# A change to a kernel

A Trainium2 kernel in raw Bass. Each change is traced through the code before it is run; then its result is given, and at the end why.

## The inputs

From the reference program:

~~~python
kernel_name = 'mk_seq_postln_d1_jaxref_r4_5a2d15'
_drawn_inputs = setup_inputs
def setup_inputs(seed: int=0):
    np.random.seed(seed)
    _w = jnp.asarray
    def _L0_attn_setup():
        import jax, jax.numpy as jnp
        import numpy as np
        DIM = 256
        HEADS = 16
        HEAD_DIM = DIM // HEADS
        B, N = (2, 512)
        SCALE = 1.0 / np.float32(np.sqrt(DIM))
        def _split_heads(t):
            b, n, _ = t.shape
            return jnp.moveaxis(t.reshape(b, n, HEADS, HEAD_DIM), 2, 0)
        key = jax.random.key(seed)
        ks = jax.random.split(key, 9)
        s = 0.02
        return {'x': jax.random.normal(ks[0], (B, N, DIM), dtype=jnp.float32), 'Wq': jax.random.normal(ks[1], (DIM, DIM), dtype=jnp.float32) * s, 'bq': jax.random.normal(ks[2], (DIM,), dtype=jnp.float32) * s, 'Wk': jax.random.normal(ks[3], (DIM, DIM), dtype=jnp.float32) * s, 'bk': jax.random.normal(ks[4], (DIM,), dtype=jnp.float32) * s, 'Wv': jax.random.normal(ks[5], (DIM, DIM), dtype=jnp.float32) * s, 'bv': jax.random.normal(ks[6], (DIM,), dtype=jnp.float32) * s, 'Wo': jax.random.normal(ks[7], (DIM, DIM), dtype=jnp.float32) * s, 'bo': jax.random.normal(ks[8], (DIM,), dtype=jnp.float32) * s}
    _L0_attn_in = _L0_attn_setup()
    def _L0_ffn_setup():
        import jax, jax.numpy as jnp
        import numpy as np
        DIM = 256
        HIDDEN = 768
        SCALE = 1.0 / 127.0
        def _dequant(w_int, dtype):
            return w_int.astype(dtype) * jnp.asarray(SCALE, dtype)
        key = jax.random.key(seed)
        k_x, k_g, k_u, k_d = jax.random.split(key, 4)
        x = jax.random.normal(k_x, (4, 512, DIM), dtype=jnp.float32)
        w_gate = jax.random.randint(k_g, (HIDDEN, DIM), -127, 128, dtype=jnp.int32)
        w_up = jax.random.randint(k_u, (HIDDEN, DIM), -127, 128, dtype=jnp.int32)
        w_down = jax.random.randint(k_d, (DIM, HIDDEN), -127, 128, dtype=jnp.int32)
        return {'x': x, 'w_gate': w_gate, 'w_up': w_up, 'w_down': w_down}
    _L0_ffn_in = _L0_ffn_setup()
    _d = {'L0_attn_x': _L0_attn_in['x'], 'L0_attn_Wq': _L0_attn_in['Wq'], 'L0_attn_bq': _L0_attn_in['bq'], 'L0_attn_Wk': _L0_attn_in['Wk'], 'L0_attn_bk': _L0_attn_in['bk'], 'L0_attn_Wv': _L0_attn_in['Wv'], 'L0_attn_bv': _L0_attn_in['bv'], 'L0_attn_Wo': _L0_attn_in['Wo'], 'L0_attn_bo': _L0_attn_in['bo'], 'L0_ffn_w_gate': _L0_ffn_in['w_gate'], 'L0_ffn_w_up': _L0_ffn_in['w_up'], 'L0_ffn_w_down': _L0_ffn_in['w_down']}
    _x0 = _d['L0_attn_x']
    _d['L0_attn_x'] = jax.random.normal(jax.random.fold_in(jax.random.key(seed), 1), (16, 1024, 256), dtype=_x0.dtype)
    del _x0
    return _d
def setup_inputs(seed=0):
    import zlib
    import numpy as np
    out = dict(_drawn_inputs(seed))
    spreads = {}
    factors = {'L0_attn_Wq': 8.0,
     'L0_attn_bq': 8.0,
     'L0_attn_Wk': 8.0,
     'L0_attn_bk': 8.0,
     'L0_attn_Wv': 8.0,
     'L0_attn_bv': 6.011,
     'L0_attn_Wo': 5.493}
    for name, (base, spread) in spreads.items():
        noise = np.random.default_rng([zlib.crc32(name.encode()), seed]).standard_normal(out[name].shape)
        drawn = base * np.exp(spread * noise) if base else spread * noise
        out[name] = jnp.asarray(drawn.astype(out[name].dtype))
    for name, factor in factors.items():
        out[name] = (out[name] * factor).astype(out[name].dtype)
    return out
~~~

## The kernel

This version passes the check below. Parts that the changes do not touch are left out, as marked.

~~~python
from contextlib import ExitStack
import concourse.bass as bass
from concourse import mybir
F32 = mybir.dt.float32
F16 = mybir.dt.float16
BF16 = mybir.dt.bfloat16
I32 = mybir.dt.int32
ALU = mybir.AluOpType
ACT = mybir.ActivationFunctionType
AX_X = mybir.AxisListType.X
RMAX = bass.bass_isa.ReduceOp.max
P = 128
BATCHES = 16
TOKENS = 1024
DIM = 256
HIDDEN = 768
HEADS = 16
HEAD_DIM = DIM // HEADS
TILES = TOKENS // P
CHUNKS = DIM // P
HCHUNKS = HIDDEN // P
HALF = 512
HALVES = TOKENS // HALF
TPH = TILES // HALVES
GROUP = 4
GROUPS = HEADS // GROUP
CHEADS = P // HEAD_DIM
VW = 2 * HEAD_DIM
VPAIR = 3 * HEAD_DIM
PAIR_HEADS = HEADS // 2
BLOCKS = HALF // VW
EPS = 1e-5
SCORE_SCALE = 1.0 / 16.0
SCORE_BOUND = 70.0
V_BOUND = 2.0 ** 16
NORM_MARGIN = 1.02
NORM_LIMIT = (SCORE_BOUND / SCORE_SCALE) ** 2
W_SCALE = 1.0 / 127.0
W_EXACT = 256.0
H_SCALE = 2.0 ** 14 / (2.0 * 256.0 * 256.0)
Q_PARTS = (0, 0, 1)
K_PARTS = (0, 1, 0)
PARTS = 2
PAIRS = GROUP // 2
ROW_TILE = 64
TOP = 2.0 ** 13
SHIFT_UNIT = 2.0 ** 15
S, U, BIAS, ESC, LIMIT, WIDE_V = 0, 1, 2, 6, 7, 8
ROWS = len(Q_PARTS) * HEAD_DIM
SHIFT_ROWS = 3
STACK = ROWS + SHIFT_ROWS
STEPS = GROUPS * HALVES * TILES
UNITS = 2 * STEPS
SEGMENTS = GROUPS * HALVES
PER_GROUP = HALVES * TILES
QK = 8
RINGS = 3
COST = {"xT": (4, 109), "x1T": (4, 109), "qk": (2, 868), "norm": (1, 216), "v": (4, 434), "out": (4, 434),
        "gate": (4, 216), "up": (4, 216), "down": (24, 108)}
PRE, POST = ("xT", "qk", "norm", "v"), ("out", "x1T", "gate", "up", "down")
def some(kind, *js):
    return [(kind, j) for j in js]
def gate_up(*gs):
    return [(kind, g) for g in gs for kind in ("gate", "up")]
def with_norms(gs, norms):
    return [item for g, j in zip(gs, norms) for item in gate_up(g) + some("norm", j)]
FULL = (some("xT", 0, 1, 2, 3) + some("qk", 0, 1, 2, 3) + some("out", 0, 1, 2, 3) + some("qk", 4, 5)
        + some("x1T", 0, 1) + some("qk", 6) + some("x1T", 2, 3) + some("qk", 7) + gate_up(0)
        + with_norms((1, 2, 3, 4, 5, 6, 7, 8), range(QK)) + gate_up(9, 10, 11) + some("v", 0)
        + some("down", 0, 1) + some("v", 1) + some("down", 2, 3) + some("v", 2, 3))
ONLY_POST = [item for item in FULL if item[0] in POST]
FIRST = (some("xT", 0, 1, 2, 3) + some("qk", *range(QK)) + some("norm", *range(QK)) + some("v", 0, 1, 2, 3))
ONLY_PRE = FIRST
def base(b):
    return len(FIRST) if isinstance(b, int) and b == 0 else len(FIRST) + len(ONLY_PRE) + len(FULL) * (b - 1)
PREPARE = 8
XMAX, SCALE = 33, 39
DECIDE, RELOAD = 48, 50
ESC_LOAD = 52
class Plan:
    def __init__(self, items, prepares):
        self.items = items
        total = sum(COST[kind][0] * COST[kind][1] for kind, _ in items)
        self.pieces = [[] for _ in range(STEPS)]
        self.starts, self.ends = [], []
        at = 0
        for n, (kind, _) in enumerate(items):
            count, cost = COST[kind]
            steps = [min(STEPS - 1, (at + cost * i + cost // 2) * STEPS // total) for i in range(count)]
            at += count * cost
            self.starts.append(steps[0])
            self.ends.append(steps[-1])
            for k in sorted(set(steps)):
                self.pieces[k].append((n, steps.index(k), count - steps[::-1].index(k)))
        self.unstarted = {p: sum(s < p for s in self.starts) for p in prepares}
        dve, act, pool = [], [], []
        left = list(prepares)
        at = 0.0
        for n, (kind, j) in enumerate(items):
            while left and self.ends[n] >= left[0]:
                at = max(at, left[0] + 1.0)
                dve.append((at, "shift", left.pop(0) // PER_GROUP, 0))
            at = max(at, self.ends[n] + (1.6 if kind in ("qk", "gate") else 1.0))
            dve.append((at, kind, j, n))
            if kind in ("qk", "gate"):
                act.append((self.ends[n] + 1.0, kind, j, n))
            if kind == "qk":
                pool.append((at + 0.1, kind, j, n))
            elif kind == "up":
                act.append((at + 0.5, kind, j, n))
                pool.append((at + 1.0, kind, j, n))
            elif kind in ("out", "down"):
                pool.append((at, kind, j, n))
                dve.append((at + 0.9, "x1" if kind == "out" else "y", j, 0))
        dve += [(p + 1.0, "shift", p // PER_GROUP, 0) for p in left]
        for s in range(SEGMENTS):
            dve += [(TILES * s + 0.55, "take", s - 1, 0), (TILES * s + 1.3, "scale", s - 1, 0)]
        order = lambda entry: entry[0]
        self.dve, self.pool = sorted(dve, key=order), sorted(pool, key=order)
        self.act = [[[(kind, j, n) for t, kind, j, n in sorted(act, key=order) if int(2 * t) == 2 * k + h]
                     for h in range(2)] for k in range(STEPS + 8)]
    def place(self, kind, j):
        return self.items.index((kind, j))
PREPARES = [PER_GROUP * g + PREPARE for g in range(GROUPS)]
FULL_PLAN, PRE_PLAN, POST_PLAN = Plan(FULL, PREPARES), Plan(ONLY_PRE, PREPARES), Plan(ONLY_POST, PREPARES[:-1])
LOADS = 4 * len(Q_PARTS)
SHIFT_LOADS = 2 * SHIFT_ROWS
GEN_FILL = GROUP * TILES * HALVES + 1
GEN_FREE = GROUP * TILES * HALVES + 2
def build(nc, x, Wq, bq, Wk, bk, Wv, bv, Wo, bo, w_gate, w_up, w_down, out):
    ctx = ExitStack()
    with ctx:
        def sb(name, shape, dt=F32):
            return ctx.enter_context(nc.sbuf_tensor(name, shape, dt))
        def sem(name):
            return ctx.enter_context(nc.semaphore(name))
# ... lines 137 to 142 left out
        xT = sb("xT", [P, CHUNKS, TOKENS])
        parts = sb("parts", [P, 2, PARTS, TOKENS], F16)
        bv_wide = sb("bv_wide", [P, DIM])
        squares = sb("squares", [P, 4, TOKENS], BF16)
# ... lines 147 to 152 left out
        h32 = sb("h32", [P, 2, HALF])
# ... lines 154 to 161 left out
        bv_col = sb("bv_col", [P, CHUNKS])
        bo_all = sb("bo_all", [P, DIM])
        ident = sb("ident", [P, P])
        blocks = sb("blocks", [P, P], BF16)
        norms = sb("norms", [P, QK])
        norm2 = sb("norm2", [P, 2])
        norm2_safe = sb("norm2_safe", [P, 2])
        norm2_all = sb("norm2_all", [P, 2])
# ... lines 170 to 205 left out
        H = HCHUNKS * HALF
        hT = [[ffn16[:, (2 * s + i) * H:(2 * s + i + 1) * H].rearrange("p (c n) -> p c n", c=HCHUNKS)
               for i in range(2)] for s in range(HALVES)]
        X1 = CHUNKS * TOKENS
        x1T = [ffn16[:, 4 * H + i * X1:4 * H + (i + 1) * X1].rearrange("p (c n) -> p c n", c=CHUNKS)
               for i in range(2)]
        in_block = flipped[:, :, :].rearrange("p f (k e) -> p f k e", e=VW)
        scaled_block = scaled[:, :, :].rearrange("p f (k e) -> p f k e", e=VW)
        psum = ctx.enter_context(nc.psum_tensor("psum", [P, 8, HALF], F32))
        bank = [psum[:, i, :] for i in range(8)]
        scores = [psum[:, 2 * s:2 * s + 2, :] for s in range(2)]
        ACC, RING = 4, 5
        parts_dram = nc.dram_tensor("parts_dram", (BATCHES, 4, PARTS, P, TOKENS), F16, kind="Internal").ap()
# ... lines 219 to 224 left out
        consts_ready = sem("consts_ready")
# ... lines 226 to 228 left out
        ring_fill, ring_free = sem("ring_fill"), sem("ring_free")
        hi_ready, squares_ready = sem("hi_ready"), sem("squares_ready")
        parts_stored = [sem("parts_stored0"), sem("parts_stored1")]
        stack_loaded = [sem("stack_loaded0"), sem("stack_loaded1")]
        norm2_ready, norm2_reduced, flag_ready = sem("norm2_ready"), sem("norm2_reduced"), sem("flag_ready")
# ... lines 234 to 237 left out
        tanh_ready, h_hi_ready, h_lo_ready = sem("tanh_ready"), sem("h_hi_ready"), sem("h_lo_ready")
# ... lines 239 to 244 left out
        def _(sp):
# ... lines 246 to 255 left out
            def store_parts(n, idx):
                sp.wait_ge(squares_ready, QK * n + 2 * idx + 2)
                sp.dma_start(parts_dram[n, idx].rearrange("j p n -> p j n"), parts[:, idx % 2, :, :]
                             ).then_inc(parts_stored[idx % 2], 16)
            def load_stack(b, g):
                slot, c, odd = g % 2, g // 2, g % 2
                for t, (stack, which) in enumerate(((qstack, Q_PARTS), (kstack, K_PARTS))):
                    src = parts_dram[b, 2 * t + c]
                    for half in range(2):
                        at = ROW_TILE * half
                        for r, part in enumerate(which):
                            sp.dma_start(stack[at + r * HEAD_DIM:at + (r + 1) * HEAD_DIM, slot, :, :],
                                         src[part].rearrange("(h d) n -> d h n", d=HEAD_DIM)[:, odd + 2 * half::4, :]
                                         ).then_inc(stack_loaded[slot], 16)
            def load_shift(b, g):
                sp.wait_ge(shift_ready, GROUPS * b + g + 1)
                n = PAIRS * TILES
                for half in range(2):
                    for r in range(SHIFT_ROWS):
                        at = ROW_TILE * half + ROWS + r
                        sp.dma_start(kstack[at:at + 1, g % 2, :, :].rearrange("o h (t n) -> o (h t) n", t=TILES),
                                     shift_parts[n * half:n * (half + 1), r, :]).then_inc(shift_loaded, 16)
            def store_result(b):
                for s in range(2):
                    sp.wait_ge(y_ready, 4 * b + 2 * (s + 1))
                    sp.dma_start(out_v[b][:, TPH * s:TPH * (s + 1), :], x_res[:, TPH * s:TPH * (s + 1), :]
                                 ).then_inc(out_stored, 16)
            sp.wait_ge(ring_free, 4)
            sp.dma_start(x_pre[:, :, :], x_v[1]).then_inc(x_pre_loaded, 16)
            for idx in range(4):
# ... lines 286 to 290 left out
            def batch(b, first, last, ahead=2):
                if not first:
                    sp.wait_ge(scores_ready, UNITS * b)
                load_stack(b, 1)
                if not last:
                    sp.wait_ge(ring_free, base(b) + 4)
                    sp.dma_start(x_pre[:, :, :], x_v[ahead:BATCHES][b]).then_inc(x_pre_loaded, 16)
                load_shift(b, 1)
                sp.wait_ge(scores_ready, UNITS * b + 2 * PER_GROUP)
                load_stack(b, 2)
                if not last:
                    store_parts(b + 1, 0)
                    store_parts(b + 1, 1)
                load_shift(b, 2)
                sp.wait_ge(scores_ready, UNITS * b + 4 * PER_GROUP)
                load_stack(b, 3)
                load_shift(b, 3)
                if not last:
                    store_parts(b + 1, 2)
                    store_parts(b + 1, 3)
                    sp.wait_ge(scores_ready, UNITS * b + 6 * PER_GROUP)
                    for s in range(2):
                        sp.wait_ge(parts_stored[s], 32 * (b + 2))
                    load_stack(b + 1, 0)
                    load_shift(b + 1, 0)
                if first:
                    sp.dma_start(x_res[:, :, :], x_v[0]).then_inc(x_res_loaded, 16)
                else:
                    store_result(b - 1)
                    sp.wait_ge(out_stored, 32 * b)
                    sp.dma_start(x_res[:, :, :], x_v[1:BATCHES][b - 1]).then_inc(x_res_loaded, 16)
# ... lines 322 to 329 left out
        def _(pool):
            step = 0
            def then(ins):
                nonlocal step
                step += 1
                ins.then_inc(pool_step, 1)
                pool.wait_ge(pool_step, step)
            then(nc.gpsimd.memset(ident[:, :], 0.0))
            nc.gpsimd.affine_select(out=ident[:, :], in_=ident[:, :], compare_op=ALU.not_equal, fill=1.0, base=0,
                                    pattern=[[-1, P]], channel_multiplier=1).then_inc(consts_ready, 1)
            then(nc.gpsimd.memset(blocks[:, :], 1.0))
            blk = blocks[:, :].rearrange("p (h d) -> p h d", d=HEAD_DIM)
            then(nc.gpsimd.affine_select(out=blk, in_=blk, compare_op=ALU.is_ge, fill=0.0, base=0,
                                         pattern=[[-HEAD_DIM, CHEADS], [0, HEAD_DIM]], channel_multiplier=1))
            nc.gpsimd.affine_select(out=blk, in_=blk, compare_op=ALU.is_ge, fill=0.0, base=HEAD_DIM - 1,
                                    pattern=[[HEAD_DIM, CHEADS], [0, HEAD_DIM]], channel_multiplier=-1
                                    ).then_inc(consts_ready, 1)
            nc.gpsimd.memset(v[:, :, :, :, HEAD_DIM:2 * HEAD_DIM].rearrange("p s t r d -> p (s t r) d"), 1.0).then_inc(consts_ready, 1)
            then(nc.gpsimd.memset(minus_half[:, :], -0.5))
            then(nc.gpsimd.memset(margin[:, :], NORM_MARGIN))
            pool.wait_ge(bounds_ready, 1)
            nc.gpsimd.partition_all_reduce(bounds_all[:, :], bounds[:, :], P, RMAX).then_inc(bounds_reduced, 1)
            def reduce_xmax(n):
                pool.wait_ge(xmax_ready, n + 1)
                nc.gpsimd.tensor_tensor(xmax_safe[:, :], xmax[:, :], margin[:, 0:1], ALU.mult)
                pool.drain()
                nc.gpsimd.partition_all_reduce(xmax_all[:, :], xmax_safe[:, :], P, RMAX).then_inc(xmax_reduced, 1)
            def square(j, n, start):
                idx, hf = j // 2, j % 2
                cols = slice(hf * HALF, (hf + 1) * HALF)
                pool.wait_ge(ring_free, start + n + 1)
                nc.gpsimd.tensor_tensor(squares[:, idx, cols], parts[:, idx % 2, 0, cols],
                                        parts[:, idx % 2, 0, cols], ALU.mult).then_inc(squares_ready, 1)
            def reduce_norms(n):
                pool.wait_ge(norm2_ready, n + 1)
                nc.gpsimd.tensor_tensor(norm2_safe[:, :], norm2[:, :], margin[:, :], ALU.mult)
                pool.drain()
                nc.gpsimd.partition_all_reduce(norm2_all[:, :], norm2_safe[:, :], P, RMAX).then_inc(norm2_reduced, 1)
            def make_rstd(j, which, b):
                tiles = slice(2 * j, 2 * j + 2)
                pool.wait_ge(stats_ready, TILES * b + 4 * which + j + 1)
                nc.gpsimd.tensor_tensor(rstd[:, tiles], vareps[:, tiles], minus_half[:, tiles], ALU.pow
                                        ).then_inc(rstd_ready, 1)
            def split_low(g, b):
                hf, hc = g // HCHUNKS, g % HCHUNKS
                pool.wait_ge(h_hi_ready, 2 * HCHUNKS * b + g + 1)
                nc.gpsimd.tensor_tensor(hT[hf][1][:, hc, :], h32[:, g % 2, :], hT[hf][0][:, hc, :], ALU.subtract
                                        ).then_inc(h_lo_ready, 1)
            def take(kind, j, n, start, post):
                if kind == "qk":
                    square(j, n, start)
                elif kind == "up":
                    split_low(j, post)
                else:
                    make_rstd(j, int(kind == "down"), post)
            def add_bias(b):
                pool.wait_ge(x_res_loaded, 16 * (b + 1))
                nc.gpsimd.tensor_tensor(x_res[:, :, :], x_res[:, :, :],
                                        bo_all[:, :].unsqueeze(1).to_broadcast([P, TILES, DIM]), ALU.add
                                        ).then_inc(x_res_biased, 1)
            def batch(b, first, last):
                plan = PRE_PLAN if first else POST_PLAN if last else FULL_PLAN
                reduced = last
                decided = last
                for at, kind, j, n in plan.pool:
                    if at >= XMAX + 4 and not reduced:
                        reduce_xmax(b + 2)
                        reduced = True
                    if at >= DECIDE - 3 and not decided:
                        reduce_norms(b + 1)
                        decided = True
                    take(kind, j, n, base(b), b - 1)
                if not reduced:
                    reduce_xmax(b + 2)
                if not decided:
                    reduce_norms(b + 1)
                add_bias(b)
            reduce_xmax(0)
            for j in range(QK):
                square(j, FIRST.index(("qk", j)), 0)
            reduce_xmax(1)
            reduce_norms(0)
            pool.wait_ge(wmax_ready, 1)
            nc.gpsimd.partition_all_reduce(wmax_all[:, :], wmax[:, :], P, RMAX).then_inc(wmax_reduced, 1)
            pool.wait_ge(bo_ready, 1)
            batch(0, True, False)
            with nc.Fori(1, BATCHES - 1, engines=[pool.engine], hint_back_edge=True) as b:
# ... lines 417 to 422 left out
        def _(act):
            score_scale = [act.alloc_register("act_scale_even"), act.alloc_register("act_scale_odd")]
            def load_scale(par):
                act.reg_load(score_scale[par], scales[0:1, par, ESC:ESC + 1].bitcast(I32))
            def hi(j, n, start, pre, par, fresh=False):
                idx, hf = j // 2, j % 2
                act.wait_ge(ring_fill, start + n + 1)
                if hf == 0 and not (fresh and idx < 2):
                    act.wait_ge(parts_stored[idx % 2], 32 * pre + 16 * (idx // 2))
                nc.scalar.activation(parts[:, idx % 2, 0, hf * HALF:(hf + 1) * HALF], bank[RING + n % RINGS],
                                     ACT.Identity, bias=scales[:, par, BIAS + idx:BIAS + idx + 1]
                                     ).then_inc(hi_ready, 1)
            def tanh(plan, g, n, start):
                act.wait_ge(ring_fill, start + n + 1)
                if g >= 2:
                    act.wait_ge(ring_free, start + plan.place("up", g - 2) + 1)
                nc.scalar.activation(tanh_out[:, g % 2, :], bank[RING + n % RINGS], ACT.Tanh, scale=0.5 * W_SCALE
                                     ).then_inc(tanh_ready, 1)
            def h_hi(g, n, start):
                act.wait_ge(ring_free, start + n + 1)
                nc.scalar.activation(hT[g // HCHUNKS][0][:, g % HCHUNKS, :], h32[:, g % 2, :], ACT.Copy
                                     ).then_inc(h_hi_ready, 1)
            def batch(b, par, first, last):
                plan = PRE_PLAN if first else POST_PLAN if last else FULL_PLAN
                def extras(k, h):
                    for kind, j, n in plan.act[k][h]:
                        if kind == "qk":
                            hi(j, n, base(b), b + 1, 1 - par)
                        elif kind == "gate":
                            tanh(plan, j, n, base(b))
                        else:
                            h_hi(j, n, base(b))
                for k in range(STEPS):
                    for pr in range(2):
                        act.wait_ge(scores_ready, UNITS * b + 2 * k + pr + 1)
                        if pr == 0 and (k >= 2 or not first):
                            act.wait_ge(pv_done, STEPS * b + k - 1)
                        nc.scalar.activation(probs[:, k % 2, 2 * pr:2 * pr + 2, :], scores[pr], ACT.Exp,
                                             scale=score_scale[par]).then_inc(probs_ready, 1)
                        extras(k, pr)
                    if k == ESC_LOAD and not last:
                        load_scale(1 - par)
                for k in range(STEPS, len(plan.act)):
                    for h in range(2):
                        extras(k, h)
            act.wait_ge(scale_ready, 1)
            load_scale(0)
            for j in range(QK):
                hi(j, FIRST.index(("qk", j)), 0, 0, 0, True)
            batch(0, 0, True, False)
            for b in range(1, BATCHES - 1, 2):
                batch(b, 1, False, False)
                batch(b + 1, 0, False, False)
            batch(BATCHES - 1, 1, False, True)
            start = base(BATCHES - 1) + len(ONLY_POST)
            for g in range(2 * HCHUNKS):
                tanh(POST_PLAN, g, POST_PLAN.place("gate", g), start)
                if g >= 1:
                    h_hi(g - 1, POST_PLAN.place("up", g - 1), start)
            h_hi(2 * HCHUNKS - 1, POST_PLAN.place("up", 2 * HCHUNKS - 1), start)
        @block.vector
        def _(dve):
            steps = 0
            def then(ins):
                nonlocal steps
                steps += 1
                ins.then_inc(dve_step, 1)
                dve.wait_ge(dve_step, steps)
            nc.vector.memset(qstack[:, :, :, :], SHIFT_UNIT).then_inc(consts_ready, 1)
            then(nc.vector.memset(rowmax[:, :], 0.0))
            for f, t in enumerate((WoT, WqT, WkT, WvT)):
                dve.wait_ge(setup_fill, f + 1)
                nc.vector.tensor_copy(t[:, :, :].rearrange("p c n -> p (c n)"), bank[f]).then_inc(setup_free, 1)
# ... lines 496 to 501 left out
            then(nc.vector.tensor_reduce(bounds[:, 1:2], bqk[:, :], AX_X, ALU.max, apply_absolute_value=True))
            nc.vector.tensor_reduce(bounds[:, 0:1], row_sums[:, :], AX_X, ALU.max).then_inc(bounds_ready, 1)
            dve.wait_ge(consts_ready, 4)
            for c in range(CHUNKS):
                ins = nc.vector.tensor_scalar(bv_wide[:, c * P:(c + 1) * P], ident[:, :], 0.0, bv_col[:, c:c + 1],
                                              ALU.mult, ALU.add)
            ins.then_inc(bv_spread, 1)
            dve.wait_ge(wo_bv_made, 1)
            nc.vector.tensor_tensor(bo_all[:, :], bank[ACC][:, 0:DIM], bo_all[:, :], ALU.add).then_inc(bo_ready, 1)
# ... lines 511 to 515 left out
            def find_xmax(n, part):
                if part == 0:
                    dve.wait_ge(x_pre_loaded, 16 * (n + 1))
                nc.vector.tensor_reduce(xmax4[:, part:part + 1],
                                        x_pre[:, 2 * part:2 * part + 2, :].rearrange("p t d -> p (t d)"), AX_X, ALU.max,
                                        apply_absolute_value=True)
                if part == 3:
                    dve.drain()
                    nc.vector.tensor_reduce(xmax[:, :], xmax4[:, :], AX_X, ALU.max).then_inc(xmax_ready, 1)
# ... lines 525 to 540 left out
            def drain_item(kind, j, n, start, pre, post, par):
                o = bank[RING + n % RINGS]
                scale = scales[:, par, :]
                if kind == "qk":
# ... lines 545 to 547 left out
                    nc.vector.scalar_tensor_tensor(out=parts[:, idx % 2, 1, cols], in0=o,
                                                   scalar=scale[:, BIAS + idx:BIAS + idx + 1],
                                                   in1=parts[:, idx % 2, 0, cols], op0=ALU.add, op1=ALU.subtract
                                                   ).then_inc(ring_free, 1)
                    return
                if kind == "gate":
                    dve.wait_ge(tanh_ready, 2 * HCHUNKS * post + j + 1)
                    gated = tanh_out[:, j % 2, :]
                    nc.vector.scalar_tensor_tensor(out=gated, in0=gated, scalar=1.0, in1=o, op0=ALU.add, op1=ALU.mult
                                                   ).then_inc(ring_free, 1)
                    return
                dve.wait_ge(ring_fill, start + n + 1)
                if kind == "xT":
                    hf, c = j // 2, j % 2
                    nc.vector.tensor_scalar(xT[:, c, hf * HALF:(hf + 1) * HALF], o, scale[:, S:S + 1], None, ALU.mult
                                            ).then_inc(ring_free, 1)
                elif kind == "norm":
                    nc.vector.tensor_reduce(norms[:, j:j + 1], o, AX_X, ALU.max).then_inc(ring_free, 1)
                    if j == QK - 1:
                        dve.drain()
                        nc.vector.tensor_reduce(norm2[:, 0:2], norms[:, :].rearrange("p (t j) -> p t j", t=2), AX_X,
                                                ALU.max).then_inc(norm2_ready, 1)
                elif kind == "v":
                    vt = v[:, par, 2 * j:2 * j + 2, :, :].rearrange("p t r (e d) -> p (t r) e d", d=HEAD_DIM)
                    nc.vector.tensor_scalar(vt[:, :, 0::2, :], o.rearrange("p (r e d) -> p r e d", e=2, d=HEAD_DIM),
                                            scale[:, U:U + 1], None, ALU.mult).then_inc(ring_free, 1)
                elif kind == "out":
                    if j == 0:
                        dve.wait_ge(x_res_biased, post + 1)
                    tiles = x_res[:, 2 * j:2 * j + 2, :].rearrange("p t d -> p (t d)")
                    nc.vector.tensor_tensor(tiles, o, tiles, ALU.add).then_inc(ring_free, 1)
                    find_stats(j)
                elif kind == "down":
                    tiles = x_res[:, 2 * j:2 * j + 2, :].rearrange("p t d -> p (t d)")
                    nc.vector.scalar_tensor_tensor(out=tiles, in0=o, scalar=down_scale[:, 0:1], in1=tiles, op0=ALU.mult,
                                                   op1=ALU.add).then_inc(ring_free, 1)
                    find_stats(j)
                elif kind == "x1T":
# ... lines 586 to 589 left out
                    nc.vector.tensor_tensor(x1T[1][:, c, cols], o, x1T[0][:, c, cols], ALU.subtract
                                            ).then_inc(ring_free, 1)
                elif kind == "up":
                    dve.wait_ge(ring_free, start + n)
                    if j >= 2:
                        dve.wait_ge(h_lo_ready, 2 * HCHUNKS * post + j - 1)
                    nc.vector.scalar_tensor_tensor(out=h32[:, j % 2, :], in0=tanh_out[:, j % 2, :],
                                                   scalar=h_scale[:, 0:1], in1=o, op0=ALU.mult, op1=ALU.mult
                                                   ).then_inc(ring_free, 1)
            def find_stats(j):
                dve.drain()
                for i in range(2):
                    nc.vector.bn_stats(stats[:, 2 * j + i, :], x_res[:, 2 * j + i, :])
                dve.drain()
                for i in range(2):
                    nc.vector.bn_aggr(meanvar[:, 2 * j + i, :], stats[:, 2 * j + i, :])
                dve.drain()
                tiles = slice(2 * j, 2 * j + 2)
                nc.vector.tensor_scalar(vareps[:, tiles], meanvar[:, tiles, 1], EPS, None, ALU.add
                                        ).then_inc(stats_ready, 1)
            def normalise(j, which, b, done):
                dve.wait_ge(rstd_ready, TILES * b + 4 * which + j + 1)
                for t in (2 * j, 2 * j + 1):
                    ins = nc.vector.tensor_scalar(x_res[:, t, :], x_res[:, t, :], meanvar[:, t, 0:1], rstd[:, t:t + 1],
                                                  ALU.subtract, ALU.mult)
                ins.then_inc(done, 1)
            def decide(b, scale):
                dve.wait_ge(norm2_reduced, b + 1)
                nc.vector.tensor_scalar(over[:, :], norm2_all[:, 0:1], norm2_all[:, 1:2],
                                        scale[:, LIMIT:LIMIT + 1], ALU.mult, ALU.is_ge)
                dve.drain()
                nc.vector.tensor_tensor(flag[:, :], over[:, :], scale[:, WIDE_V:WIDE_V + 1], ALU.max
                                        ).then_inc(flag_ready, 1)
            general = dve.alloc_register("dve_general")
            def prepare_shift(n, at, first=False):
                o = bank[RING + at % RINGS]
                with dve.If_eq(general, 1):
# ... lines 627 to 636 left out
                    R = GROUP * TILES
# ... lines 638 to 655 left out
            def take_segment(b, s):
                hf = s % HALVES
                dve.wait_ge(pv_done, STEPS * b + TILES * (s + 1))
                nc.vector.transpose(flipped[:, hf, :], bank[ACC]).then_inc(acc_free, 1)
            def scale_segment(s):
                g, hf = s // HALVES, s % HALVES
                c, odd = g // 2, g % 2
                at, sums = odd * HEAD_DIM, (1 - odd) * HEAD_DIM
                dve.drain()
                nc.vector.reciprocal(inv[:, hf, :], in_block[:, hf, :, sums])
                dve.drain()
                nc.vector.tensor_tensor(scaled_block[:, hf, :, at:at + HEAD_DIM], in_block[:, hf, :, at:at + HEAD_DIM],
                                        inv[:, hf, :].unsqueeze(2).to_broadcast([P, BLOCKS, HEAD_DIM]), ALU.mult)
                if odd:
                    dve.drain()
                    nc.vector.transpose(outT[:, c, hf * HALF:(hf + 1) * HALF], scaled[:, hf, :]).then_inc(out_ready, 1)
            def batch(b, par, first, last):
                plan = PRE_PLAN if first else POST_PLAN if last else FULL_PLAN
                def once(k):
                    if XMAX <= k < XMAX + 4:
                        find_xmax(b + 2, k - XMAX)
                    if k == SCALE:
                        find_scale(b + 2, scales[:, par, :])
                    if k == DECIDE:
                        decide(b + 1, scales[:, 1 - par, :])
                        dve.wait_ge(flag_ready, b + 2)
                        nc.vector.tensor_copy(over[:, :], norm2_all[:, 0:1])
                    if k == RELOAD:
                        dve.reg_load(general, flag[0:1, 0:1])
                done = 0
                for at, kind, j, n in plan.dve:
                    while done < int(at) and not last:
                        once(done)
                        done += 1
                    if kind == "shift":
                        prepare_shift(GROUPS * b + j + 1, plan.unstarted[PER_GROUP * j + PREPARE])
                    elif kind in ("take", "scale") and j < 0:
                        if not first and kind == "take":
                            take_segment(b - 1, SEGMENTS - 1)
                        elif not first:
                            scale_segment(SEGMENTS - 1)
                    elif kind == "take":
                        take_segment(b, j)
                    elif kind == "scale":
                        scale_segment(j)
                    elif kind == "x1":
                        normalise(j, 0, b - 1, x1_ready)
                    elif kind == "y":
                        normalise(j, 1, b - 1, y_ready)
                    else:
                        drain_item(kind, j, n, base(b), b + 1, b - 1, 1 - par)
            def tail(b):
                take_segment(b, SEGMENTS - 1)
                scale_segment(SEGMENTS - 1)
                start = base(b) + len(ONLY_POST)
                for n, (kind, j) in enumerate(ONLY_POST):
                    drain_item(kind, j, n, start, None, b, 0)
                    if kind in ("out", "down") and j:
                        normalise(j - 1, int(kind == "down"), b, x1_ready if kind == "out" else y_ready)
                    if kind in ("out", "down") and j == 3:
                        normalise(3, int(kind == "down"), b, x1_ready if kind == "out" else y_ready)
# ... lines 717 to 771 left out
        def _(pe):
            def mm(o, lhsT, rhs, start, stop):
                return nc.tensor.matmul(o, lhsT, rhs, start=start, stop=stop)
            def flip(o, src):
                return nc.tensor.transpose(o, src, ident[:, :])
# ... lines 777 to 785 left out
            def flip_weights(f):
                if f >= 4:
                    pe.wait_ge(setup_free, f - 3)
                for i in range(4):
                    ins = flip(bank[f % 4][:, i * P:(i + 1) * P], tiles[4 * f + i])
                ins.then_inc(setup_fill, 1)
# ... lines 792 to 801 left out
            def do_item(plan, n, lo, hi, start, pre, post, w_parts, fresh=False):
# ... lines 803 to 807 left out
                if kind in ("xT", "x1T"):
                    hf, c = j // 2, j % 2
                    if kind == "xT" and j == 0 and lo == 0:
                        pe.wait_ge(x_pre_loaded, 16 * (pre + 1))
                    if kind == "x1T" and lo == 0:
                        pe.wait_ge(x1_ready, 4 * post + 2 * hf + 2)
# ... lines 814 to 816 left out
                elif kind == "qk":
                    idx, hf = j // 2, j % 2
                    w, c = (WqT, WkT)[idx // 2], idx % 2
                    if j < 2 and lo == 0:
                        pe.wait_ge(ring_free, start + plan.place("xT", 2 * hf + 1) + 1)
                    for k in range(lo, hi):
                        ins = mm(o, w[:, k, c * P:(c + 1) * P], xT[:, k, hf * HALF:(hf + 1) * HALF],
                                 k == 0, k == CHUNKS - 1)
                elif kind == "norm":
                    pe.wait_ge(squares_ready, QK * pre + j + 1)
                    ins = mm(o, blocks[:, :], squares[:, j // 2, (j % 2) * HALF:(j % 2 + 1) * HALF], True, True)
                elif kind == "v":
                    for i, k in [(m // CHUNKS, m % CHUNKS) for m in range(lo, hi)]:
                        t = 2 * j + i
# ... lines 831 to 839 left out
                elif kind in ("gate", "up"):
                    w = gateT if kind == "gate" else upT
                    hf, hc = j // HCHUNKS, j % HCHUNKS
                    if kind == "gate" and hc == 0 and lo == 0:
                        pe.wait_ge(ring_free, start + plan.place("x1T", 2 * hf + 1) + 1)
                    for m in range(lo, hi):
                        k, i = m // 2, m % 2
# ... lines 847 to 864 left out
            def stack_here(b, g):
                pe.wait_ge(stack_loaded[g % 2], 16 * LOADS * (2 * b + g // 2 + 1))
# ... lines 867 to 898 left out
            def products(b, par, k, first):
                g, t = k // PER_GROUP, k % TILES
                pe.wait_ge(probs_ready, UNITS * b + 2 * k + 2)
                if k == 0:
                    pe.wait_ge(ring_free, base(b))
                if t == 0 and (k or not first):
                    pe.wait_ge(acc_free, SEGMENTS * b + k // TILES)
                for h in range(GROUP):
                    at = (g % 2) * HEAD_DIM
                    ins = mm(bank[ACC][VW * h:VW * (h + 1), :], v[:, par, t, (g // 2) * GROUP + h, at:at + VW],
                             probs[:, k % 2, h, :], t == 0, t == TILES - 1)
                ins.then_inc(pv_done, 1)
            def batch(b, par, first, last, w_parts):
                plan = PRE_PLAN if first else POST_PLAN if last else FULL_PLAN
                for k in range(STEPS):
                    if k == RELOAD and not last:
                        pe.wait_ge(flag_ready, b + 2)
                    score(b, k, first)
                    if k == RELOAD and not last:
                        pe.reg_load(general, flag[0:1, 0:1])
                    if k:
                        products(b, par, k - 1, first)
                    elif not first:
                        products(b - 1, 1 - par, STEPS - 1, False)
                    if k in plan.unstarted:
                        g, at = k // PER_GROUP, plan.unstarted[k]
                        nb = b if g < GROUPS - 1 else b + 1
                        prepare_shift(GROUPS * b + g + 1, nb, (g + 1) % GROUPS, at, base(b) + at - RINGS + 1)
                    for n, lo, hi in plan.pieces[k]:
                        do_item(plan, n, lo, hi, base(b), b + 1, b - 1, w_parts)
            def everything(w_parts):
                batch(0, 0, True, False, w_parts)
                for b in range(1, BATCHES - 1, 2):
                    batch(b, 1, False, False, w_parts)
                    batch(b + 1, 0, False, False, w_parts)
                batch(BATCHES - 1, 1, False, True, w_parts)
                products(BATCHES - 1, 1, STEPS - 1, False)
                for n in range(len(ONLY_POST)):
                    do_item(POST_PLAN, n, 0, COST[ONLY_POST[n][0]][0], base(BATCHES - 1) + len(ONLY_POST), None,
                            BATCHES - 1, w_parts)
# ... lines 939 to 953 left out
_INS = ["L0_attn_x", "L0_attn_Wq", "L0_attn_bq", "L0_attn_Wk", "L0_attn_bk", "L0_attn_Wv", "L0_attn_bv",
        "L0_attn_Wo", "L0_attn_bo", "L0_ffn_w_gate", "L0_ffn_w_up", "L0_ffn_w_down"]
def kernel(**inputs):
# ... lines 957 to 962 left out
    for name in _INS:
        a = _np.ascontiguousarray(inputs[name])
        arrays[f"in_{name}"] = a
        args.append(nc.dram_tensor(f"in_{name}", a.shape, _mybir.dt.from_np(a.dtype), kind="ExternalInput").ap())
    args.append(nc.dram_tensor("out_0", (BATCHES, TOKENS, DIM), _mybir.dt.float32, kind="ExternalOutput").ap())
# ... lines 968 to 971 left out
~~~

## The check

Each version is built for the chip and then run in the instruction-level simulator with its race detector on. The run must end, and the outputs must be finite and agree with the reference within bounds. A version can fail by a data race, a semaphore race, a deadlock, NaN or inf, wrong values, a read of memory that it has not written, or a refusal by the build. The simulator fills memory that was never written with NaN and refuses most reads of bytes that still belong to an earlier tile.

## Change 1, to the kernel above

~~~diff
--- before.py
+++ after.py
@@ -55,28 +55,27 @@
 PER_GROUP = HALVES * TILES
 QK = 8
 RINGS = 3
-COST = {"xT": (4, 109), "x1T": (4, 109), "qk": (2, 868), "norm": (1, 216), "v": (4, 434), "out": (4, 434),
+COST = {"xT": (4, 109), "x1T": (4, 109), "qk": (2, 868), "norm": (1, 330), "v": (4, 434), "out": (4, 434),
         "gate": (4, 216), "up": (4, 216), "down": (24, 108)}
 PRE, POST = ("xT", "qk", "norm", "v"), ("out", "x1T", "gate", "up", "down")
 def some(kind, *js):
     return [(kind, j) for j in js]
 def gate_up(*gs):
     return [(kind, g) for g in gs for kind in ("gate", "up")]
-def with_norms(gs, norms):
-    return [item for g, j in zip(gs, norms) for item in gate_up(g) + some("norm", j)]
 FULL = (some("xT", 0, 1, 2, 3) + some("qk", 0, 1, 2, 3) + some("out", 0, 1, 2, 3) + some("qk", 4, 5)
-        + some("x1T", 0, 1) + some("qk", 6) + some("x1T", 2, 3) + some("qk", 7) + gate_up(0)
-        + with_norms((1, 2, 3, 4, 5, 6, 7, 8), range(QK)) + gate_up(9, 10, 11) + some("v", 0)
-        + some("down", 0, 1) + some("v", 1) + some("down", 2, 3) + some("v", 2, 3))
+        + some("x1T", 0, 1) + some("qk", 6) + some("x1T", 2, 3) + some("qk", 7) + gate_up(0, 1)
+        + some("norm", 0) + gate_up(2, 3) + some("norm", 1) + gate_up(4, 5, 6, 7, 8, 9, 10, 11)
+        + some("v", 0, 1) + some("down", 0, 1, 2, 3) + some("v", 2, 3))
 ONLY_POST = [item for item in FULL if item[0] in POST]
-FIRST = (some("xT", 0, 1, 2, 3) + some("qk", *range(QK)) + some("norm", *range(QK)) + some("v", 0, 1, 2, 3))
+FIRST = (some("xT", 0, 1, 2, 3) + some("qk", *range(QK)) + some("norm", 0, 1) + some("v", 0, 1, 2, 3))
 ONLY_PRE = FIRST
 def base(b):
     return len(FIRST) if isinstance(b, int) and b == 0 else len(FIRST) + len(ONLY_PRE) + len(FULL) * (b - 1)
 PREPARE = 8
-XMAX, SCALE = 33, 39
-DECIDE, RELOAD = 48, 50
-ESC_LOAD = 52
+XMAX, SCALE = 18, 54
+POOL_REDUCE = 46
+DECIDE, RELOAD = 50, 52
+ESC_LOAD = 58
 class Plan:
     def __init__(self, items, prepares):
         self.items = items
@@ -107,14 +106,13 @@
             if kind == "qk":
                 pool.append((at + 0.1, kind, j, n))
             elif kind == "up":
-                act.append((at + 0.5, kind, j, n))
-                pool.append((at + 1.0, kind, j, n))
+                pool.append((at + 0.2, kind, j, n))
             elif kind in ("out", "down"):
                 pool.append((at, kind, j, n))
                 dve.append((at + 0.9, "x1" if kind == "out" else "y", j, 0))
         dve += [(p + 1.0, "shift", p // PER_GROUP, 0) for p in left]
         for s in range(SEGMENTS):
-            dve += [(TILES * s + 0.55, "take", s - 1, 0), (TILES * s + 1.3, "scale", s - 1, 0)]
+            dve += [(TILES * s + 0.55, "take", s - 1, 0), (TILES * s + (1.3 if s else 2.7), "scale", s - 1, 0)]
         order = lambda entry: entry[0]
         self.dve, self.pool = sorted(dve, key=order), sorted(pool, key=order)
         self.act = [[[(kind, j, n) for t, kind, j, n in sorted(act, key=order) if int(2 * t) == 2 * k + h]
@@ -162,8 +160,8 @@
         bv_col = sb("bv_col", [P, CHUNKS])
         bo_all = sb("bo_all", [P, DIM])
         ident = sb("ident", [P, P])
-        blocks = sb("blocks", [P, P], BF16)
-        norms = sb("norms", [P, QK])
+        heads = sb("heads", [P, VW], BF16)
+        norms = sb("norms", [P, 2])
         norm2 = sb("norm2", [P, 2])
         norm2_safe = sb("norm2_safe", [P, 2])
         norm2_all = sb("norm2_all", [P, 2])
@@ -295,19 +293,19 @@
                 if not last:
                     sp.wait_ge(ring_free, base(b) + 4)
                     sp.dma_start(x_pre[:, :, :], x_v[ahead:BATCHES][b]).then_inc(x_pre_loaded, 16)
+                    store_parts(b + 1, 0)
+                    store_parts(b + 1, 1)
                 load_shift(b, 1)
                 sp.wait_ge(scores_ready, UNITS * b + 2 * PER_GROUP)
                 load_stack(b, 2)
                 if not last:
-                    store_parts(b + 1, 0)
-                    store_parts(b + 1, 1)
+                    store_parts(b + 1, 2)
+                    store_parts(b + 1, 3)
                 load_shift(b, 2)
                 sp.wait_ge(scores_ready, UNITS * b + 4 * PER_GROUP)
                 load_stack(b, 3)
                 load_shift(b, 3)
                 if not last:
-                    store_parts(b + 1, 2)
-                    store_parts(b + 1, 3)
                     sp.wait_ge(scores_ready, UNITS * b + 6 * PER_GROUP)
                     for s in range(2):
                         sp.wait_ge(parts_stored[s], 32 * (b + 2))
@@ -337,13 +335,11 @@
             then(nc.gpsimd.memset(ident[:, :], 0.0))
             nc.gpsimd.affine_select(out=ident[:, :], in_=ident[:, :], compare_op=ALU.not_equal, fill=1.0, base=0,
                                     pattern=[[-1, P]], channel_multiplier=1).then_inc(consts_ready, 1)
-            then(nc.gpsimd.memset(blocks[:, :], 1.0))
-            blk = blocks[:, :].rearrange("p (h d) -> p h d", d=HEAD_DIM)
-            then(nc.gpsimd.affine_select(out=blk, in_=blk, compare_op=ALU.is_ge, fill=0.0, base=0,
-                                         pattern=[[-HEAD_DIM, CHEADS], [0, HEAD_DIM]], channel_multiplier=1))
-            nc.gpsimd.affine_select(out=blk, in_=blk, compare_op=ALU.is_ge, fill=0.0, base=HEAD_DIM - 1,
-                                    pattern=[[HEAD_DIM, CHEADS], [0, HEAD_DIM]], channel_multiplier=-1
-                                    ).then_inc(consts_ready, 1)
+            then(nc.gpsimd.memset(heads[:, :], 1.0))
+            then(nc.gpsimd.affine_select(out=heads[:, :], in_=heads[:, :], compare_op=ALU.is_ge, fill=0.0, base=0,
+                                         pattern=[[-HEAD_DIM, VW]], channel_multiplier=1))
+            nc.gpsimd.affine_select(out=heads[:, :], in_=heads[:, :], compare_op=ALU.is_ge, fill=0.0, base=HEAD_DIM - 1,
+                                    pattern=[[HEAD_DIM, VW]], channel_multiplier=-1).then_inc(consts_ready, 1)
             nc.gpsimd.memset(v[:, :, :, :, HEAD_DIM:2 * HEAD_DIM].rearrange("p s t r d -> p (s t r) d"), 1.0).then_inc(consts_ready, 1)
             then(nc.gpsimd.memset(minus_half[:, :], -0.5))
             then(nc.gpsimd.memset(margin[:, :], NORM_MARGIN))
@@ -390,19 +386,13 @@
             def batch(b, first, last):
                 plan = PRE_PLAN if first else POST_PLAN if last else FULL_PLAN
                 reduced = last
-                decided = last
-                for at, kind, j, n in plan.pool:
-                    if at >= XMAX + 4 and not reduced:
+                for at, kind, j, n in plan.pool + [(STEPS, None, 0, 0)]:
+                    if at >= POOL_REDUCE and not reduced:
+                        reduce_norms(b + 1)
                         reduce_xmax(b + 2)
                         reduced = True
-                    if at >= DECIDE - 3 and not decided:
-                        reduce_norms(b + 1)
-                        decided = True
-                    take(kind, j, n, base(b), b - 1)
-                if not reduced:
-                    reduce_xmax(b + 2)
-                if not decided:
-                    reduce_norms(b + 1)
+                    if kind:
+                        take(kind, j, n, base(b), b - 1)
                 add_bias(b)
             reduce_xmax(0)
             for j in range(QK):
@@ -438,20 +428,14 @@
                     act.wait_ge(ring_free, start + plan.place("up", g - 2) + 1)
                 nc.scalar.activation(tanh_out[:, g % 2, :], bank[RING + n % RINGS], ACT.Tanh, scale=0.5 * W_SCALE
                                      ).then_inc(tanh_ready, 1)
-            def h_hi(g, n, start):
-                act.wait_ge(ring_free, start + n + 1)
-                nc.scalar.activation(hT[g // HCHUNKS][0][:, g % HCHUNKS, :], h32[:, g % 2, :], ACT.Copy
-                                     ).then_inc(h_hi_ready, 1)
             def batch(b, par, first, last):
                 plan = PRE_PLAN if first else POST_PLAN if last else FULL_PLAN
                 def extras(k, h):
                     for kind, j, n in plan.act[k][h]:
                         if kind == "qk":
                             hi(j, n, base(b), b + 1, 1 - par)
-                        elif kind == "gate":
+                        else:
                             tanh(plan, j, n, base(b))
-                        else:
-                            h_hi(j, n, base(b))
                 for k in range(STEPS):
                     for pr in range(2):
                         act.wait_ge(scores_ready, UNITS * b + 2 * k + pr + 1)
@@ -477,9 +461,6 @@
             start = base(BATCHES - 1) + len(ONLY_POST)
             for g in range(2 * HCHUNKS):
                 tanh(POST_PLAN, g, POST_PLAN.place("gate", g), start)
-                if g >= 1:
-                    h_hi(g - 1, POST_PLAN.place("up", g - 1), start)
-            h_hi(2 * HCHUNKS - 1, POST_PLAN.place("up", 2 * HCHUNKS - 1), start)
         @block.vector
         def _(dve):
             steps = 0
@@ -489,6 +470,7 @@
                 ins.then_inc(dve_step, 1)
                 dve.wait_ge(dve_step, steps)
             nc.vector.memset(qstack[:, :, :, :], SHIFT_UNIT).then_inc(consts_ready, 1)
+            nc.vector.memset(norm2[:, :], 0.0)
             then(nc.vector.memset(rowmax[:, :], 0.0))
             for f, t in enumerate((WoT, WqT, WkT, WvT)):
                 dve.wait_ge(setup_fill, f + 1)
@@ -563,10 +545,11 @@
                                             ).then_inc(ring_free, 1)
                 elif kind == "norm":
                     nc.vector.tensor_reduce(norms[:, j:j + 1], o, AX_X, ALU.max).then_inc(ring_free, 1)
-                    if j == QK - 1:
+                    if j == 1:
                         dve.drain()
-                        nc.vector.tensor_reduce(norm2[:, 0:2], norms[:, :].rearrange("p (t j) -> p t j", t=2), AX_X,
-                                                ALU.max).then_inc(norm2_ready, 1)
+                        nc.vector.tensor_reduce(norm2[0:ROW_TILE, 0:1], norms[0:ROW_TILE, :], AX_X, ALU.max)
+                        nc.vector.tensor_reduce(norm2[ROW_TILE:P, 1:2], norms[ROW_TILE:P, :], AX_X, ALU.max
+                                                ).then_inc(norm2_ready, 1)
                 elif kind == "v":
                     vt = v[:, par, 2 * j:2 * j + 2, :, :].rearrange("p t r (e d) -> p (t r) e d", d=HEAD_DIM)
                     nc.vector.tensor_scalar(vt[:, :, 0::2, :], o.rearrange("p (r e d) -> p r e d", e=2, d=HEAD_DIM),
@@ -596,6 +579,9 @@
                     nc.vector.scalar_tensor_tensor(out=h32[:, j % 2, :], in0=tanh_out[:, j % 2, :],
                                                    scalar=h_scale[:, 0:1], in1=o, op0=ALU.mult, op1=ALU.mult
                                                    ).then_inc(ring_free, 1)
+                    dve.drain()
+                    nc.vector.tensor_copy(hT[j // HCHUNKS][0][:, j % HCHUNKS, :], h32[:, j % 2, :]
+                                          ).then_inc(h_hi_ready, 1)
             def find_stats(j):
                 dve.drain()
                 for i in range(2):
@@ -823,8 +809,10 @@
                         ins = mm(o, w[:, k, c * P:(c + 1) * P], xT[:, k, hf * HALF:(hf + 1) * HALF],
                                  k == 0, k == CHUNKS - 1)
                 elif kind == "norm":
-                    pe.wait_ge(squares_ready, QK * pre + j + 1)
-                    ins = mm(o, blocks[:, :], squares[:, j // 2, (j % 2) * HALF:(j % 2 + 1) * HALF], True, True)
+                    pe.wait_ge(squares_ready, QK * pre + QK - 1 + j)
+                    for idx in range(4):
+                        ins = mm(o[VW * idx:VW * (idx + 1), :], heads[:, :], squares[:, idx, j * HALF:(j + 1) * HALF],
+                                 True, True)
                 elif kind == "v":
                     for i, k in [(m // CHUNKS, m % CHUNKS) for m in range(lo, hi)]:
                         t = 2 * j + i
~~~

### Trace

1. The diff, hunk by hunk.
   - Plan constants: `norm` costs 330 and there are two norm items. FULL is reordered. XMAX is 18, SCALE 54, POOL_REDUCE 46, DECIDE 50, RELOAD 52, ESC_LOAD 58.
   - `Plan`: the ACT entry of `up` is gone, the Pool entry moves to +0.2, and segment 0 `scale` moves to 2.7.
   - SBUF: `blocks` [P,P] becomes `heads` [P,32], and `norms` becomes [P,2].
   - SP: `store_parts` 0 and 1 move ahead of `load_shift(b, 1)`, and 2 and 3 ahead of `load_shift(b, 2)`.
   - Pool: `heads` is built, and the two reductions are merged at 46.
   - ACT: `h_hi` is removed, with its use in the tail.
   - DVE: `norm2` memset, norm reductions on partition halves, and the `h_hi` copy after `up`.
   - PE: a norm item is four matmuls into 32-row bands of one ring bank.

2. `heads`. The selects keep p - 16c >= 0 and 15 - p + 16c >= 0. Column 0 keeps p 0..15 and column 7 keeps p 112..127. Column 8 needs p >= 128, so columns 8..31 are all zero, which leaves finite zeros in rows 8..31 of each band. The two `then` calls remain and the last select increments `consts_ready`. The total is still ident, heads, v and qstack = 4, which matches `dve.wait_ge(consts_ready, 4)`.

3. Norm matmuls. Output rows are 0:32, 32:64, 64:96 and 96:128, with 512 fp32 columns in one bank. Does the second `start=True` damage the first band? The Trainium skill's PSUM page confines the clear to the bank and the quadrants written, and clears only bits, so each band stands. Operands are BF16, [128,32] against [128,512]. Item 0 reads half 0 of each idx, which squares 0, 2, 4 and 6 write. Its wait is 8*pre+7, which covers j=6. Item 1 waits 8*pre+8, which covers j=7.

4. `norm2`. Rows 0:64 hold idx 0 and 1 (q) and go to column 0. Rows 64:128 hold idx 2 and 3 (k) and go to column 1. The other halves come from the memset, which precedes a `then` wait on DVE. A drain stands between the `norms` write and its reads. The reuse is covered too: `decide` waits `norm2_reduced`, and that follows Pool's read of `norm2`, before the next batch's norms. This holds.

5. `h_hi` on DVE. `h32` is written, `dve.drain()` follows, then the copy increments `h_hi_ready`. `split_low` waits `2 * HCHUNKS * b + g + 1`, still one increment per g. Can `h32` be overwritten early? For j=2 the wait is h_lo_ready >= 12*post+1, so Pool has finished slot 0, and Pool itself waited for the copy. The old `hT` data was read by `down` items that DVE has already drained. ACT's `tanh` still waits ring_free for up g-2. No wait is left without an incrementer.

6. Pool's merged reduction. In PRE_PLAN the total is 1744 + 13888 + 660 + 6944 = 23236, or 363.06 per step. The last piece of qk7 has midpoint 1744 + 12152 + 1302 = 15198, step 41. Its Pool time is near 42.7 < 46, so all squares precede `reduce_norms`. In FULL the total is 63028, 984.8 per step, and norm 1 has midpoint 31727, step 32, ahead of 46. `find_xmax` runs at 18..21, ahead of 46 too. `find_scale` at 54 follows the Pool reduction at 46; its body is partly left out. No cycle shows here.

7. SP order in a FULL batch. SP now runs `load_stack(b,1)`, x_pre, `store_parts(b+1,0)`, `store_parts(b+1,1)`, `load_shift(b,1)`. The second store waits squares_ready >= 8(b+1)+4, which needs qk3. Is qk3 computed before group 1 begins at k=16? Its last midpoint is 1744 + 5208 + 1302 = 8254, and 8254*64//63028 = 8. Yes. For `load_shift(b,2)`, qk7 is needed before k=32. Its midpoint is 22584 + 1302 = 23886, step 24. Yes.

8. The same order in batch 0, which uses PRE_PLAN. `store_parts(1,0)` needs qk1, midpoint 1744 + 1736 + 1302 = 4782, step 13. `store_parts(1,1)` runs `sp.wait_ge(squares_ready, QK * n + 2 * idx + 2)` = 8+2+2 = 12. The setup gives 8 squares and batch 0's qk0..qk3 give the other 4. The last piece of qk3 is 8254*64//23236 = 22, so PE finishes it only in its step 22, after `score(0, 22, True)`. `square(3, ...)` waits `ring_free` at start+n+1 with n=7, so it cannot run before DVE drains that item, and DVE and ACT need PE's fill.

9. What PE needs at k=16. PER_GROUP is 16, so k=16 starts group 1, slot 1 of `kstack`. Its three shift rows per half are written only by `load_shift(0, 1)`, which increments `shift_loaded`. SP issues that call after the wait for 12, in program order on one sequencer, so the DMAs do not exist until the wait passes. The body of `score` is left out. Group 1 products nonetheless need those rows, and the load is unconditional, so its waiting on `shift_loaded` is the ordering the scheme requires.

10. The cycle. PE at step 16 waits for the shift rows of group 1. SP waits for squares_ready 12. Pool's fourth square waits for qk3. qk3 is issued by PE at steps 21 and 22. Was it open before? Previously these stores followed `load_shift(0, 1)` and stood before `load_shift(0, 2)`, needed at k=32. The old total of 24304 put qk3 at 8254*64//24304 = 21 < 32, so it was clear. Can another engine break the new cycle? ACT and DVE only follow PE's items, and the setup squares stop at 8. Nothing does.

11. The second move. `store_parts(1, 3)` before `load_shift(0, 2)` waits squares_ready 16, hence qk7 at PE step 41, while group 2 starts at k=32. That is a second cycle of the same form, later.

12. Weighing. The `norm2`, `heads`, `h_hi` and Pool changes close. The SP reorder holds for FULL batches and fails for batch 0, whose plan spreads the qk items over 42 steps. The cycle comes from fixed program orders and semaphore counts, so it is met on every schedule, about a quarter into batch 0. The wait in `score` is an unprinted link; without it the fault would be a read of `kstack` rows that are not yet written. The forecast is a deadlock.

Verdict before the run: it deadlocks (chance of passing: 4 in 100).

### Result

The version deadlocked.

~~~text
DeadlockException: Deadlock detected!
simulate(): machine quiescent with 13 timeline(s) still parked — deadlock:
  Core 0: PL waits for DVE, DVE waits for PE, PE waits for SP, SP waits for PL.
  The program has branches, so an instruction said to be still to come may never run.
  Core 0: PL is stuck at I-722 (TensorTensor, kernel.py:357): ring_free (Sem123) is 24 and must be >= 25. DVE I-7565 (TensorScalarPtr, kernel.py:530) would add 1, but comes 5 instructions after I-7559, where DVE is stuck; 839 more instructions would add to it.
  Core 0: DVE is stuck at I-7559 (StreamTranspose, kernel.py:645): pv_done (Sem139) is 15 and must be >= 16. PE I-57044 (Matmult, kernel.py:760) would add 1, but comes 8 instructions a
~~~

## Trying a fix

Steps 8 to 10 found it. `ring_free` 24 against 25 is 18 + 6 + 1, qk2's square; DVE sits in `take_segment` with `pv_done` 15 of 16, so PE stopped at step 16. PE's line is cut. Step 11's second cycle needs the same repair: batch 0's old store places.

~~~diff
--- before.py
+++ after.py
@@ -294,10 +294,14 @@
                     sp.wait_ge(ring_free, base(b) + 4)
                     sp.dma_start(x_pre[:, :, :], x_v[ahead:BATCHES][b]).then_inc(x_pre_loaded, 16)
-                    store_parts(b + 1, 0)
-                    store_parts(b + 1, 1)
+                    if not first:
+                        store_parts(b + 1, 0)
+                        store_parts(b + 1, 1)
                 load_shift(b, 1)
                 sp.wait_ge(scores_ready, UNITS * b + 2 * PER_GROUP)
                 load_stack(b, 2)
-                if not last:
+                if first:
+                    store_parts(b + 1, 0)
+                    store_parts(b + 1, 1)
+                elif not last:
                     store_parts(b + 1, 2)
                     store_parts(b + 1, 3)
@@ -306,4 +310,7 @@
                 load_stack(b, 3)
                 load_shift(b, 3)
+                if first:
+                    store_parts(b + 1, 2)
+                    store_parts(b + 1, 3)
                 if not last:
                     sp.wait_ge(scores_ready, UNITS * b + 6 * PER_GROUP)
~~~

In batch 0 `load_shift(0, 1)` no longer waits for next-batch squares; qk3 ends at PE step 22, before group 2 at 32, and the stores for qk5 and qk7 follow `load_shift(0, 3)`. Each batch still makes four stores, so `parts_stored` counts hold. FULL batches keep the new order, with qk3 at 8 and qk7 at 24. The remaining risk is a fault in later steps or left-out lines that this early stop hid. Chance of passing: 84 in 100.

The patched version passed the check.

The pass shows batch 0 getting past both cycles and no second fault behind them; the patched version was not run on a chip. The patch cures the fault and keeps the new order in FULL batches, giving up the earlier stores in batch 0. In batch 0, `store_parts(1, 0)` right after `load_shift(0, 1)` would be another place. The patch has two hunks, and no run tested either alone. "Each batch still makes four stores" is false: the last batch makes none (`elif not last`). It made none before the patch either, so the `parts_stored` counts still hold.

## Why change 1 failed

The deciding rule comes from the code: a wait in SP's program must not depend on PE work that stands behind a load which SP issues later. Before the change each batch 0 store stood where its qk item ends before the step that needs the next shift load, which kept these lines safe. A chip would hang too (not run), since the cycle is of semaphore waits.

The trace in hindsight. The cause was reached. Steps 8 to 10 decided it, by finding SP's wait for 12 ahead of the group 1 shift load.

Step 10 is false in "qk3 is issued by PE at steps 21 and 22". The first piece is 7386·64//23236 = 20, so the steps are 20 and 22. The cycle stands. Step 12's "over 42 steps" counts from step 0: the qk pieces themselves fall in steps 2178·64//23236 = 5 to 41.

The trace named qk3 as the blocker. Pool parks one square earlier, on qk2 (last piece in step 6518·64//23236 = 17), which is also beyond step 16.

Step 9 rested on the left-out `score`; "PE waits for SP" in the result bears out that link. PE's own line is cut, so that the wait is for the shift rows is inferred: SP had issued `load_stack(0, 1)` before the stores, and `load_shift(0, 1)` stood behind them. The second cycle of step 11 was not reached in the failing run. The patched version lacks it: in batch 0 stores 2 and 3 follow `load_shift(b, 3)`.

To carry over. When a store that waits on computed data moves ahead of a load on the same issuing queue, compute for each plan, the first batch's included, the step that produces the data and the step that needs the load. No engine on the data's path may have to pass work that waits for that load before the data is ready.
